# A change to a kernel

A Trainium2 kernel in raw Bass. Each change is traced through the code before it is run; then its result is given, and at the end why.

## The reference

~~~python
import numpy as np
import jax
import jax.numpy as jnp
def _softmax(x, axis=-1):
    return jax.nn.softmax(x, axis=axis)
def _gelu(x):
    return jax.nn.gelu(x, approximate=True)
def _silu(x):
    return jax.nn.silu(x)
def _sigmoid(x):
    return jax.nn.sigmoid(x)
def _layernorm(x, axis=-1, eps=1e-05):
    m = jnp.mean(x, axis=axis, keepdims=True)
    v = jnp.var(x, axis=axis, keepdims=True)
    return (x - m) / jnp.sqrt(v + eps)
def _scatter_add(tgt, idx, src, axis=0):
    return tgt.at[idx].add(src)
def _segment_sum(src, seg, n):
    return jax.ops.segment_sum(src, seg, n)
kernel_name = 'mk_adj_preln_d1_adj_r2_539ac5'
def setup_inputs(seed: int=0):
    np.random.seed(seed)
    _w = jnp.asarray
    def _rec_inputs():
        import jax
        import jax.numpy as jnp
        _gk = jax.random.key(seed)
        x = -0.0002928 + 1 * jax.random.normal(jax.random.fold_in(_gk, 1), (4096, 256), jnp.float32)
        _a = jax.random.bernoulli(jax.random.fold_in(_gk, 2), 0.00390625, (4096, 4096))
        adj = _a.astype(jnp.int32)
        return (x, adj)
    x, adj = _rec_inputs()
    def _L0_gnn_setup():
        import jax, jax.numpy as jnp
        import numpy as np
        N = 4096
        IN_F = 256
        OUT_F = 256
        ALPHA = 0.2
        NEG_INF = -9000000000000000.0
        key = jax.random.key(seed)
        k1, k2, k3, k4, k5 = jax.random.split(key, 5)
        x = jax.random.normal(k1, (N, IN_F), dtype=jnp.float32)
        adj = jax.random.randint(k2, (N, N), 0, 2, dtype=jnp.int32)
        W = jax.random.normal(k3, (OUT_F, IN_F), dtype=jnp.float32) / np.sqrt(IN_F)
        a1 = jax.random.normal(k4, (OUT_F,), dtype=jnp.float32) / np.sqrt(2 * OUT_F)
        a2 = jax.random.normal(k5, (OUT_F,), dtype=jnp.float32) / np.sqrt(2 * OUT_F)
        return {'x': x, 'adj': adj, 'W': W, 'a1': a1, 'a2': a2}
    _L0_gnn_all = _L0_gnn_setup()
    _L0_gnn_in = {k: v for k, v in _L0_gnn_all.items() if k in ('W', 'a1', 'a2')}
    del _L0_gnn_all
    return {'x': x, 'adj': adj, 'L0_gnn_W': _L0_gnn_in['W'], 'L0_gnn_a1': _L0_gnn_in['a1'], 'L0_gnn_a2': _L0_gnn_in['a2']}
def reference(x, adj, L0_gnn_W, L0_gnn_a1, L0_gnn_a2):
    import jax
    import jax.numpy as jnp
    def _L0_gnn_ref(x, adj, W, a1, a2):
        import jax, jax.numpy as jnp
        import numpy as np
        N = 4096
        IN_F = 256
        OUT_F = 256
        ALPHA = 0.2
        NEG_INF = -9000000000000000.0
        h = x @ W.T
        src = h @ a1
        dst = h @ a2
        e = jax.nn.leaky_relu(src[:, None] + dst[None, :], negative_slope=ALPHA)
        e = jnp.where(adj == 0, jnp.float32(NEG_INF), e)
        attention = jax.nn.softmax(e, axis=1)
        h_prime = attention @ h
        return h_prime
    h = jnp.maximum(_layernorm(x, axis=-1), 0.0)
    x = x + _L0_gnn_ref(h, adj, L0_gnn_W, L0_gnn_a1, L0_gnn_a2)
    return x
_drawn_inputs = setup_inputs
def setup_inputs(seed=0):
    import zlib
    import numpy as np
    out = dict(_drawn_inputs(seed))
    spreads = {}
    factors = {'L0_gnn_a1': 4.192}
    for name, (base, spread) in spreads.items():
        noise = np.random.default_rng([zlib.crc32(name.encode()), seed]).standard_normal(out[name].shape)
        drawn = base * np.exp(spread * noise) if base else spread * noise
        out[name] = jnp.asarray(drawn.astype(out[name].dtype))
    for name, factor in factors.items():
        out[name] = (out[name] * factor).astype(out[name].dtype)
    return out
~~~

## The kernel

This version passes the check below. Parts that the changes do not touch are left out, as marked.

~~~python
import concourse.bass as bass
from concourse import mybir
from contextlib import ExitStack
import math
def gat_layer(nc, x, adj, adj_t, w, w_t, a1, a2, out):
    fp32, fp16, u32 = mybir.dt.float32, mybir.dt.float16, mybir.dt.uint32
    ALU, ACT, AX = mybir.AluOpType, mybir.ActivationFunctionType, mybir.AxisListType
    P = 128
    N, F = x.shape
    T = N // P
    KC = F // P
    FW = F + 2
    FD = F + 1
    FP = F + 32
    EPS = 1e-5
    W_PARTS = (slice(0, F), slice(F, FW))
    RB = 8
    NG = T // RB
    WG = RB * P
    HALF = RB // 2
    U = 8
    Q = T // U
    R = 4
    AHEAD = 2
    LATE = 4
    CLOSING = 3
    ROWS_TOGETHER = ((0, 2), (2, 4), (4, 6), (6, 7), (7, 8))
    SOON = T - LATE
    BUSY_START, BUSY_SUMS = 1, 1
    XB = 4
    CT = 512 // P
    CW = CT * P
    PARTS = {0: ((0, 2), (2, 4), (4, 6), (6, 8)), 1: ((0, 4), (4, 8))}
    LOW_PARTS = {0: ((0, 4), (4, 8)), 1: ((0, 4), (4, 8))}
    X_CHUNKS = [(0, 2), (2, 4)] + [(a, a + XB) for a in range(XB, T, XB)]
    BATCHES = [(0, 2), (2, 4), (4, 8), (8, 12), (12, 18), (18, 24), (24, 32)]
    BATCH_OF = {t: m for m, (a, b) in enumerate(BATCHES) for t in range(a, b)}
    BY_VECTOR = [26]
    BY_SCALAR = [0, 1] + list(range(4, 14, 2)) + [15, 19, 21, 23, 24, 25, 29]
    BY_GPSIMD = [2] + list(range(3, 15, 2)) + [14, 16, 17, 18, 20, 22, 27, 28, 30, 31]
    HIGH_BY_VECTOR = []
    HIGH_BY_SCALAR = [2, 6] + list(range(14, T, 2))
    HIGH_BY_GPSIMD = [0, 4, 8, 10, 12]
    SHIFTED = [0, 2, 3, 4, 5, 6]
    KEPT_BY_VECTOR = []
    KEPT_BY_SCALAR = list(range(0, T))
    RN = 8
    RT = 8
    HN_UP = 2.0 ** 11
    W_UP = 2.0 ** 15
    P_UP = 2.0 ** 15
    H_DOWN = 2.0 ** -15
    ONE_UP = 2.0 ** 14
    DEN_LOW = 2.0 ** -6 * P_UP * ONE_UP
    DEN_TINY = 1e-30
    NEG_INF = -9e15
    SLOPE = 0.2
    GC = 4
    D_MARGIN = 1.05 * 2.0 ** 20
    H_UP = HN_UP * W_UP * H_DOWN
    NORM_TINY = 1e-36
    ctx = ExitStack()
    with ctx:
        def sb(name, shape, dt=fp32):
            return ctx.enter_context(nc.sbuf_tensor(name, shape, dt))
        def sem(name):
            return ctx.enter_context(nc.semaphore(name))
        x_sb = sb("x_sb", [P, T, F])
# ... lines 69 to 73 left out
        p_hi = sb("p_hi", [P, R, WG], fp16)
        p_lo = sb("p_lo", [P, R, WG], fp16)
        rows_sb = sb("rows_sb", [P, RB, FD])
# ... lines 77 to 95 left out
        den_scale = sb("den_scale", [P, 1])
# ... lines 97 to 118 left out
        den = sb("den", [P, T])
        inv_den = sb("inv_den", [P, T])
        c_turned = sb("c_turned", [T, P])
        den_least = sb("den_least", [P, 1])
        den_low = sb("den_low", [P, 1])
        den_is_low = sb("den_is_low", [P, 1])
# ... lines 125 to 131 left out
        c_flat = nc.dram_tensor("c_flat", [T, P], fp32, kind="Internal").ap()
        ps = ctx.enter_context(nc.psum_tensor("ps", [P, 8, 512], fp32))
# ... lines 134 to 136 left out
        TB = len(banks_t)
        LAST_IN_BANK_D_TURNED = max(t for t in range(T) if t % TB == TB - 1)
# ... lines 139 to 143 left out
        def in_halves(kept_w):
            return kept_w[:, :, 0:F].rearrange("p c (o n) -> p c o n", o=KC)
# ... lines 146 to 159 left out
        dve_step = sem("dve_step")
# ... lines 161 to 190 left out
        v_hi_gpsimd = sem("v_hi_gpsimd")
        h_kept_vector = sem("h_kept_vector")
        d_most_ready = sem("d_most_ready")
        d_all_spread = sem("d_all_spread")
        d_top_ready = sem("d_top_ready")
        d_early_ready = sem("d_early_ready")
        d_safe_ready = sem("d_safe_ready")
        c_exp_ready = sem("c_exp_ready")
        c_col_ready = sem("c_col_ready")
        s_spread = sem("s_spread")
        gp_ready = sem("gp_ready")
        v_lo_ready = sem("v_lo_ready")
        v_ones_ready = sem("v_ones_ready")
        weights_ready = sem("weights_ready")
        p_hi_ready = sem("p_hi_ready")
        p_lo_ready = sem("p_lo_ready")
        slot_free = sem("slot_free")
        rows_done = sem("rows_done")
        rows_kept = sem("rows_kept")
        den_ready = sem("den_ready")
        inv_den_ready = sem("inv_den_ready")
        out_ready = sem("out_ready")
        last_stored = sem("last_stored")
        rows_free = sem("rows_free")
        c_blocks_ready = sem("c_blocks_ready")
        c_flat_stored = sem("c_flat_stored")
        c_row_loaded = sem("c_row_loaded")
        out_stored = [sem(f"out_stored{k}") for k in range(RB)]
        low_ready = sem("low_ready")
        low_counted = sem("low_counted")
        plain_known = sem("plain_known")
        d_col_ready = sem("d_col_ready")
        d_col_turned = sem("d_col_turned")
        d_row_kept = sem("d_row_kept")
        d_flat_stored = sem("d_flat_stored")
        d_row_loaded = sem("d_row_loaded")
        stores_complete = sem("stores_complete")
# ... lines 228 to 243 left out
        out_v = out.rearrange("(t p) f -> p t f", p=P)
        edges = adj_t.bitcast(u32)
        def turned(part, t):
            ring = hnt_hi if part == "hi" else hnt_lo
            return ring[:, :, t % RT * P:(t % RT + 1) * P]
        def parts_of(table, t, m):
            k0, k1 = table[t][m]
            return slice(k0 * P, k1 * P), m == len(table[t]) - 1, m + 1
        def high_part_of(t):
            for tiles_of, ready in ((HIGH_BY_VECTOR, v_hi_vector), (HIGH_BY_SCALAR, v_hi_scalar),
                                    (HIGH_BY_GPSIMD, v_hi_gpsimd)):
                if t in tiles_of:
                    return ready, tiles_of.index(t) + 1
        def kept(t):
            for tiles_of, ready in ((KEPT_BY_VECTOR, h_kept_vector), (KEPT_BY_SCALAR, h_kept)):
                if t in tiles_of:
                    return ready, tiles_of.index(t) + 1
        def all_kept(engine):
            engine.wait_ge(h_kept, len(KEPT_BY_SCALAR))
            if KEPT_BY_VECTOR:
                engine.wait_ge(h_kept_vector, len(KEPT_BY_VECTOR))
        def in_chunks(bank):
            return ps[:, bank, 0:F].rearrange("p (c n) -> p c n", c=KC)
        block = ctx.enter_context(nc.Block())
        @block.sync
        def _(sp):
            sp.dma_start(w_nat[:], w_v).then_inc(w_nat_loaded, 16)
            for m, (t0, t1) in enumerate(X_CHUNKS):
                sp.dma_start(x_sb[:, t0:t1, :], x_v[:, t0:t1, :]).then_inc(x_loaded[m], 16)
            def load_edges(u, t, g):
                sp.dma_start(adj_sb[:, u % R, :], edges[bass.ds(t * P, P), bass.ds(g * WG, WG)])\
                  .then_inc(adj_loaded[u % R], 16)
            def load_tiles(g, q, first):
                for u in range(U):
                    if u >= R or not first:
                        sp.wait_ge(weights_ready, g * T + q * U + (u - R + 1))
                    load_edges(u, q * U + u, g)
            load_tiles(0, 0, True)
            def load_c(g):
                sp.dma_start(c_row[:, g * WG:(g + 1) * WG],
                             c_flat.rearrange("t p -> (t p)")[g * WG:(g + 1) * WG].partition_broadcast(P))\
                  .then_inc(c_row_loaded, 16)
            load_tiles(0, 1, False)
            sp.wait_ge(c_flat_stored, 16 * (P // T))
            for g in range(1, NG):
                load_c(g)
                if 1 + g < Q:
                    load_tiles(0, 1 + g, False)
            with sp.Fori(1, NG) as g:
                with sp.Fori(0, Q) as q:
                    load_tiles(g, q, False)
            for k in range(RB):
                sp.wait_ge(out_ready, (NG - 1) * RB + k + 1)
                sp.dma_start(out_v[:, (NG - 1) * RB + k, :], rows_sb[:, k, 0:F]).then_inc(last_stored, 16)
            sp.wait_ge(plain_known, 1)
            needed = sp.value_load(plain_needed[0:1, 0:1], min_val=0, max_val=1)
            with sp.If(needed > 0):
                sp.wait_ge(last_stored, 16 * RB)
                sp.sem_inc(stores_complete, 1)
                sp.wait_ge(d_row_kept, 1)
                sp.dma_start(c_flat, c_turned[:]).then_inc(d_flat_stored, 16)
                sp.wait_ge(d_flat_stored, 16)
                sp.dma_start(d_row[:], c_flat.rearrange("t p -> (t p)").partition_broadcast(P)).then_inc(d_row_loaded, 16)
                with sp.Fori(0, T) as b:
                    sp.dma_start(adj_rows, adj.bitcast(u32)[bass.ds(b * P, P), :]).then_inc(adj_rows_loaded, 16)
                    sp.wait_ge(block_out_ready, b + 1)
                    sp.dma_start(out_v[:, bass.ds(b, 1), :], rows_sb[:, 0:1, 0:F]).then_inc(block_stored, 16)
                    sp.wait_ge(block_stored, b * 16 + 16)
                    sp.sem_inc(blocks_finished, 1)
            sp.wait_ge(last_stored, 16 * RB)
        @block.gpsimd
        def _(pool):
            nc.gpsimd.memset(ones[:], 1.0).then_inc(consts_ready, 1)
            nc.gpsimd.memset(eps_sb[:], EPS / HN_UP ** 2).then_inc(consts_ready, 1)
            pool.wait_ge(consts_ready, 2)
            nc.gpsimd.affine_select(out=ident[:], in_=ones[:], compare_op=ALU.is_equal, fill=0.0,
                                    base=0, pattern=[[-1, P]], channel_multiplier=1).then_inc(consts_ready, 1)
            nc.gpsimd.memset(norm_tiny[:], NORM_TINY).then_inc(norm_tiny_ready, 1)
            pool.sem_inc(rows_free, RB)
            nc.gpsimd.memset(v_sb[:, :, 0, F:FD], ONE_UP).then_inc(v_ones_ready, 1)
            def normalise(t):
                pool.wait_ge(rstd_ready, BATCH_OF[t] + 1)
                if t >= RN:
                    pool.wait_ge(hn_turned, t - RN + 1)
                nc.gpsimd.tensor_scalar(hn_sb[:, t % RN, :], x_sb[:, t, :], moments[:, t, 0:1], rstd[:, t:t + 1],
                                        ALU.subtract, ALU.mult).then_inc(hn_gpsimd_ready, 1)
            def value_hi(t):
                pool.wait_ge(*kept(t + 1))
                nc.gpsimd.tensor_copy(v_sb[:, t:t + 2, 0, 0:F], h_sb[:, t:t + 2, 0:F]).then_inc(v_hi_gpsimd, 1)
            pool.wait_ge(norms_ready, 1)
            nc.gpsimd.tensor_scalar(wa_norm[:], norms[:, 0:1], norms[:, 1:2], W_UP ** 2, ALU.mult, ALU.mult)\
                .then_inc(pool_step, 1)
            pool.wait_ge(pool_step, 1)
            for n, factor in enumerate((-0.8, 0.8, -0.8 * H_DOWN)):
                nc.gpsimd.tensor_scalar(exp_scale[:, n:n + 1], wa_norm[:], factor / H_UP, None, ALU.mult)\
                    .then_inc(scales_ready, 1)
            pool.wait_ge(w_scale_ready, 1)
            nc.gpsimd.tensor_scalar(den_scale[:], w_scale[:, 0:1], H_UP / ONE_UP / W_UP, None, ALU.mult)\
                .then_inc(scales_ready, 1)
# ... lines 343 to 347 left out
            normalise(7)
            pool.wait_ge(wa_hi_ready, 1)
            nc.gpsimd.tensor_copy(w2_hi[:], w_hi[:, :, F + 1:FW].to_broadcast([P, KC, P])).then_inc(w2_ready, 1)
            normalise(9)
            normalise(11)
# ... lines 353 to 361 left out
            value_hi(8)
            normalise(27)
            normalise(28)
            normalise(30)
            normalise(31)
            value_hi(10)
            value_hi(12)
            pool.wait_ge(c_blocks_ready, 1)
            for b in range(P // T):
                pool.dma_start(c_flat[:, b * T:(b + 1) * T], c_blocks[b * T:(b + 1) * T, :]).then_inc(c_flat_stored, 16)
            with pool.Fori(0, NG - 1) as g:
                for k in range(RB):
                    pool.wait_ge(out_ready, g * RB + (k + 1))
                    pool.dma_start(out_v[:, bass.ds(g * RB + k, 1), :], rows_sb[:, k:k + 1, 0:F])\
                        .then_inc(out_stored[k], 16)
                for k in range(RB):
                    pool.wait_ge(out_stored[k], g * 16 + 16)
                    pool.sem_inc(rows_free, 1)
        @block.scalar
        def _(act):
            def std_of(m):
                t0, t1 = BATCHES[m]
                act.wait_ge(moments_ready, t1)
                nc.scalar.activation(std[:, t0:t1], moments[:, t0:t1, 1], ACT.Sqrt,
                                     bias=eps_sb[:, 0:1], scale=HN_UP ** -2).then_inc(std_ready, 1)
            def keep_h(t):
                act.wait_ge(h_done, t + 1)
                nc.scalar.activation(h_sb[:, t, :], ps[:, bank_h + t % 2, 0:FW], ACT.Copy, scale=H_DOWN)\
                    .then_inc(h_kept, 1)
            def normalise(t):
                act.wait_ge(shift_ready, SHIFTED.index(BATCH_OF[t]) + 1)
                if t >= RN:
                    act.wait_ge(hn_turned, t - RN + 1)
                nc.scalar.activation(hn_sb[:, t % RN, :], x_sb[:, t, :], ACT.Identity, bias=shift[:, t:t + 1],
                                     scale=rstd[:, t:t + 1]).then_inc(hn_scalar_ready, 1)
            for n, a in enumerate((a1, a2)):
                act.dma_start(a_rows[n * KC:(n + 1) * KC, :], a.rearrange("(c p) -> c p", p=P)).then_inc(a_loaded, 16)
            def split_hn_hi(t):
                act.wait_ge(hn_turned, t + 1)
                if t >= RT:
                    act.wait_ge(h_done, t - RT + 1)
                nc.scalar.activation(turned("hi", t), in_chunks(banks_t[t % TB]), ACT.Relu).then_inc(hnt_hi_ready, 1)
            def value_hi(t):
                act.wait_ge(*kept(t + 1))
                nc.scalar.activation(v_sb[:, t:t + 2, 0, 0:F], h_sb[:, t:t + 2, 0:F], ACT.Copy).then_inc(v_hi_scalar, 1)
            def exp_c(m):
                k0, k1 = PARTS[0][m]
                bank, column = bank_s + k0 // CT, k0 % CT * P
                act.wait_ge(c_bias_ready, 1)
                act.wait_ge(s_spread, k0 // CT + 1)
                nc.scalar.activation(c_row[:, k0 * P:k1 * P], ps[:, bank, column:column + (k1 - k0) * P], ACT.Exp,
                                     bias=exp_bias[:, 0:1], scale=exp_scale[:, 0:1]).then_inc(c_exp_ready, 1)
            def hi_part(t, m):
                part, last, count = parts_of(PARTS, t, m)
                act.wait_ge(gp_ready, 1)
                if last:
                    act.wait_ge(weights_ready, t + 1)
                else:
                    act.wait_ge(part_weights_ready[t], count)
                nc.scalar.activation(p_hi[:, t, part], p_sb[:, t, part], ACT.Copy, scale=p_scale[:, t:t + 1])\
                    .then_inc(p_hi_ready if last else part_hi_ready[t], 1)
            def exp_gp(tiles, n):
                act.wait_ge(gp_args_ready, n)
                nc.scalar.activation(gp[:, :, tiles], gp_args[:, :, tiles], ACT.Exp).then_inc(gp_ready, 1)
            def split_hi(u, t, n):
                act.wait_ge(weights_ready, n + (u + 1))
                act.wait_ge(slot_free, n + (u + 1))
                nc.scalar.activation(p_hi[:, u % R, :], p_sb[:, u % R, :], ACT.Copy, scale=p_scale[:, bass.ds(t, 1)])\
                    .then_inc(p_hi_ready, 1)
# ... lines 431 to 443 left out
            act.wait_ge(w_scale_ready, 1)
            nc.scalar.activation(in_halves(w_hi)[:, 0], w_in_psum[:, 0], ACT.Copy, scale=w_scale[:, 0:1]).then_inc(w_hi_ready, 1)
            act.wait_ge(w_turned, 2)
            act.wait_ge(w_scale_ready, 1)
            nc.scalar.activation(in_halves(w_hi)[:, 1], w_in_psum[:, 1], ACT.Copy, scale=w_scale[:, 0:1]).then_inc(w_hi_ready, 1)
            act.wait_ge(w_turned, KC)
            act.wait_ge(wa_scale_ready, 1)
            nc.scalar.activation(w_hi[:, :, F:FW], wa_in_psum, ACT.Copy, scale=wa_scale[:, 0:1]).then_inc(wa_hi_ready, 1)
            normalise(0)
            std_of(1)
# ... lines 454 to 593 left out
            split_hi(7, 31, 24)
            def keep_rows(g):
                for k in range(RB):
                    act.wait_ge(rows_free, g * RB + (k + 1))
                    act.wait_ge(rows_done, g * RB + (k + 1))
                    nc.scalar.activation(rows_sb[:, k, :], ps[:, k, 0:FD], ACT.Copy).then_inc(rows_kept, 1)
                act.sem_inc(slot_free, 1)
            def tiles_later(g, ahead):
                for u in range(U):
                    if u == ahead:
                        keep_rows(g - 1)
                    split_hi(u, u, g * T)
                with act.Fori(1, Q) as q:
                    for u in range(U):
                        split_hi(u, q * U + u, g * T + q * U)
            tiles_later(1, 1)
            with act.Fori(2, NG) as g:
                tiles_later(g, AHEAD)
            act.wait_ge(plain_known, 1)
            needed = act.value_load(plain_needed[0:1, 0:1], min_val=0, max_val=1)
            with act.If(needed > 0):
                act.wait_ge(d_col_turned, 1)
                nc.scalar.activation(c_turned[:], ps[0:T, 0, 0:P], ACT.Copy).then_inc(d_row_kept, 1)
                with act.Fori(0, T) as b:
                    act.wait_ge(scores_ready, b + 1)
                    nc.scalar.activation(scores, scores, ACT.Exp, bias=row_max[:, 1:2], accum_out=row_sum[:])\
                        .then_inc(exp_ready, 1)
        @block.vector
        def _(dve):
            steps = [0]
            def link(instruction):
                steps[0] += 1
                instruction.then_inc(dve_step, 1)
                dve.wait_ge(dve_step, steps[0])
            def stats_of(t):
                for m, (t0, _) in enumerate(X_CHUNKS):
                    if t == t0:
                        dve.wait_ge(x_loaded[m], 16)
                nc.vector.bn_stats(stats[:, t, :], x_sb[:, t, :]).then_inc(stats_ready, 1)
            def gather(t):
                dve.wait_ge(stats_ready, t + 1)
                nc.vector.bn_aggr(moments[:, t, :], stats[:, t, :]).then_inc(moments_ready, 1)
            def rstd_of(m):
                dve.wait_ge(std_ready, m + 1)
                batch = slice(*BATCHES[m])
                nc.vector.reciprocal(rstd[:, batch], std[:, batch]).then_inc(rstd_ready, 1)
            def shift_of(m):
                batch = slice(*BATCHES[m])
                dve.wait_ge(rstd_ready, m + 1)
                nc.vector.scalar_tensor_tensor(out=shift[:, batch], in0=moments[:, batch, 0], scalar=-1.0,
                                               in1=rstd[:, batch], op0=ALU.mult, op1=ALU.mult).then_inc(shift_ready, 1)
            def split_hn_lo(t):
                dve.wait_ge(hnt_hi_ready, t + 1)
                nc.vector.scalar_tensor_tensor(out=turned("lo", t), in0=in_chunks(banks_t[t % TB]), scalar=0.0,
                                               in1=turned("hi", t), op0=ALU.max, op1=ALU.subtract)\
                    .then_inc(hnt_lo_ready, 1)
            def normalise(t):
                dve.wait_ge(rstd_ready, BATCH_OF[t] + 1)
                if t >= RN:
                    dve.wait_ge(hn_turned, t - RN + 1)
                nc.vector.tensor_scalar(hn_sb[:, t % RN, :], x_sb[:, t, :], moments[:, t, 0:1], rstd[:, t:t + 1],
                                        ALU.subtract, ALU.mult).then_inc(hn_vector_ready, 1)
            def value_lo(t):
                dve.wait_ge(*high_part_of(t))
                nc.vector.tensor_tensor(v_sb[:, t:t + 2, 1, 0:F], h_sb[:, t:t + 2, 0:F], v_sb[:, t:t + 2, 0, 0:F], ALU.subtract)\
                    .then_inc(v_lo_ready, 1)
            def weights_part(t, m):
                part, last, _ = parts_of(PARTS, t, m)
                dve.wait_ge(c_exp_ready, len([e for _, e in PARTS[0] if e <= PARTS[t][m][1]]))
                if m == 0:
                    dve.wait_ge(gp_ready, 1)
                    dve.wait_ge(adj_loaded[t], 16)
                nc.vector.scalar_tensor_tensor(out=p_sb[:, t, part], in0=c_row[:, part], scalar=g_col[:, t:t + 1],
                                               in1=adj_sb[:, t, part], op0=ALU.max, op1=ALU.min)\
                    .then_inc(weights_ready if last else part_weights_ready[t], 1)
            def low_part(t, m):
                part, last, count = parts_of(LOW_PARTS, t, m)
                k1 = LOW_PARTS[t][m][1]
                if last:
                    dve.wait_ge(p_hi_ready, t + 1)
                else:
                    n = [i for i, (_, e) in enumerate(PARTS[t]) if e == k1][0]
                    dve.wait_ge(part_hi_ready[t], n + 1)
                nc.vector.scalar_tensor_tensor(out=p_lo[:, t, part], in0=p_sb[:, t, part], scalar=p_scale[:, t:t + 1],
                                               in1=p_hi[:, t, part], op0=ALU.mult, op1=ALU.subtract)\
                    .then_inc(p_lo_ready if last else part_lo_ready[t], 1)
            def edge_weights(u, t, loads, g):
                dve.wait_ge(adj_loaded[u % R], loads)
                nc.vector.scalar_tensor_tensor(out=p_sb[:, u % R, :], in0=c_row[:, bass.ds(g * WG, WG)],
                                               scalar=g_col[:, bass.ds(t, 1)], in1=adj_sb[:, u % R, :],
                                               op0=ALU.max, op1=ALU.min).then_inc(weights_ready, 1)
            def split_lo(u, t, n):
                dve.wait_ge(p_hi_ready, n + (u + 1))
                nc.vector.scalar_tensor_tensor(out=p_lo[:, u % R, :], in0=p_sb[:, u % R, :], scalar=p_scale[:, bass.ds(t, 1)],
                                               in1=p_hi[:, u % R, :], op0=ALU.mult, op1=ALU.subtract)\
                    .then_inc(p_lo_ready, 1)
# ... lines 690 to 697 left out
            dve.wait_ge(norms_ready, 1)
            nc.vector.reciprocal(w_scale[:], norms[:]).then_inc(w_scale_ready, 1)
            rstd_of(0)
            dve.wait_ge(w_scale_ready, 1)
# ... lines 702 to 822 left out
            dve.wait_ge(h_kept, SOON - 1)
            nc.vector.tensor_reduce(d_most[:], h_sb[:, 0:SOON - 1, F + 1], AX.X, ALU.max).then_inc(d_most_ready, 1)
            split_hn_lo(30)
            split_hn_lo(31)
# ... lines 827 to 830 left out
            dve.wait_ge(d_all_spread, 1)
            nc.vector.tensor_reduce(d_top[:], ps[:, bank_d, 0:LATE * P], AX.X, ALU.max).then_inc(d_top_ready, 1)
            dve.wait_ge(d_turned, 1)
            nc.vector.tensor_reduce(d_early[:], ps[:, banks_t[-1], 0:P], AX.X, ALU.max).then_inc(d_early_ready, 1)
            dve.wait_ge(d_top_ready, 1)
            dve.wait_ge(d_early_ready, 1)
            nc.vector.tensor_scalar(d_safe[:], d_top[:], d_early[:, 0:1], D_MARGIN, ALU.max, ALU.add).then_inc(d_safe_ready, 1)
            dve.wait_ge(scales_ready, 5)
            dve.wait_ge(d_safe_ready, 1)
            nc.vector.tensor_scalar(exp_bias[:], d_safe[:], exp_scale[:, 2:3], None, ALU.mult).then_inc(c_bias_ready, 1)
            dve.wait_ge(c_bias_ready, 1)
            nc.vector.tensor_scalar(gp_args[:, 0, 0:R], h_sb[:, 0:R, F + 1], exp_scale[:, 1:2],
                                    exp_bias[:, 0:1], ALU.mult, ALU.add).then_inc(g_args_ready, 1)
            dve.wait_ge(g_args_ready, 1)
            nc.vector.tensor_scalar(gp_args[:, 1, 0:R], gp_args[:, 0, 0:R], 0.25, math.log(P_UP), ALU.mult, ALU.add)\
# ... lines 846 to 858 left out
            nc.vector.tensor_scalar(gp_args[:, 0, R:T], h_sb[:, R:T, F + 1], exp_scale[:, 1:2],
                                    exp_bias[:, 0:1], ALU.mult, ALU.add).then_inc(g_args_ready, 1)
            edge_weights(2, 2, 16, 0)
            low_part(1, 1)
# ... lines 863 to 965 left out
            def group_den(g):
                dve.wait_ge(rows_kept, g * RB + RB)
                nc.vector.tensor_scalar(den[:, bass.ds(g * RB, RB)], rows_sb[:, :, F], den_scale[:, 0:1],
                                        DEN_TINY, ALU.mult, ALU.max).then_inc(den_ready, 1)
            def group_inverse(g):
                dve.wait_ge(den_ready, g + 1)
                nc.vector.reciprocal(inv_den[:, bass.ds(g * RB, RB)], den[:, bass.ds(g * RB, RB)])\
                    .then_inc(inv_den_ready, 1)
            def rows_out(g, k):
                b = g * RB + k
                dve.wait_ge(inv_den_ready, g + 1)
                nc.vector.scalar_tensor_tensor(out=rows_sb[:, k:k + 1, 0:F], in0=rows_sb[:, k:k + 1, 0:F],
                                               scalar=inv_den[:, bass.ds(b, 1)], in1=x_sb[:, bass.ds(b, 1), :],
                                               op0=ALU.mult, op1=ALU.add).then_inc(out_ready, 1)
            def tiles(g, q, first, rows):
                for u in range(U):
                    if rows and u == 0:
                        group_den(g - 1)
                    edge_weights(u, q * U + u, g * (32 * Q) + q * 32 + 16 * (u // R + 1), g)
                    if rows and u == 0:
                        group_inverse(g - 1)
                    if u > 0 or not first:
                        split_lo(u - 1, q * U + (u - 1), g * T + q * U)
                    if rows:
                        rows_out(g - 1, u)
            dve.wait_ge(c_row_loaded, 16 * (NG - 1))
            with dve.Fori(1, NG) as g:
                tiles(g, 0, True, False)
                tiles(g, 1, False, True)
                with dve.Fori(2, Q) as q:
                    tiles(g, q, False, False)
                split_lo(U - 1, T - 1, g * T + (T - U))
            for k, k1 in ROWS_TOGETHER:
                b, b1 = (NG - 1) * RB + k, (NG - 1) * RB + k1
                dve.wait_ge(rows_done, b1)
                link(nc.vector.tensor_scalar(den[:, b:b1], ps[:, k:k1, F], den_scale[:, 0:1], DEN_TINY,
                                             ALU.mult, ALU.max))
                link(nc.vector.reciprocal(inv_den[:, b:b1], den[:, b:b1]))
                if k == 0:
                    dve.wait_ge(rows_free, (NG - 1) * RB + RB)
                for n in range(k1 - k):
                    nc.vector.scalar_tensor_tensor(out=rows_sb[:, k + n, 0:F], in0=ps[:, k + n, 0:F],
                                                   scalar=inv_den[:, b + n:b + n + 1], in1=x_sb[:, b + n, :],
                                                   op0=ALU.mult, op1=ALU.add).then_inc(out_ready, 1)
            link(nc.vector.tensor_reduce(den_least[:], den[:], AX.X, ALU.min))
            nc.vector.tensor_tensor(den_is_low[:], den_least[:], den_low[:], ALU.is_lt).then_inc(low_ready, 1)
            dve.wait_ge(low_counted, 1)
            nc.vector.tensor_scalar(plain_needed[:], ps[0:1, 0, 0:1], 1.0, None, ALU.min).then_inc(plain_known, 1)
            dve.wait_ge(plain_known, 1)
            needed = dve.value_load(plain_needed[0:1, 0:1], min_val=0, max_val=1)
            with dve.If(needed > 0):
                link(nc.vector.tensor_scalar(unit[:], wa_norm[:], 1.0 / H_UP, None, ALU.mult))
                nc.vector.tensor_scalar(d_col[:], h_sb[:, :, F + 1], unit[:, 0:1], None, ALU.mult).then_inc(d_col_ready, 1)
                link(nc.vector.tensor_scalar(s_col[:], h_sb[:, :, F], unit[:, 0:1], None, ALU.mult))
                dve.wait_ge(stores_complete, 1)
                dve.wait_ge(d_row_loaded, 16)
                SCORE_STEPS = 8
                with dve.Fori(0, T) as b:
                    def ordered(step, instruction):
                        instruction.then_inc(score_step, 1)
                        dve.wait_ge(score_step, b * SCORE_STEPS + (step + 1))
                    ordered(0, nc.vector.tensor_scalar(scores, d_row[:], s_col[:, bass.ds(b, 1)], None, ALU.add))
                    ordered(1, nc.vector.scalar_tensor_tensor(out=scores, in0=scores, scalar=SLOPE, in1=scores,
                                                              op0=ALU.mult, op1=ALU.max))
                    dve.wait_ge(adj_rows_loaded, b * 16 + 16)
                    ordered(2, nc.vector.scalar_tensor_tensor(out=scores, in0=adj_rows, scalar=0.0, in1=scores,
                                                              op0=ALU.not_equal, op1=ALU.mult))
                    ordered(3, nc.vector.tensor_scalar(masks, adj_rows, 0.0, NEG_INF, ALU.is_equal, ALU.mult))
                    ordered(4, nc.vector.tensor_tensor(scores, scores, masks, ALU.add))
                    ordered(5, nc.vector.tensor_reduce(row_max[:, 0:1], scores, AX.X, ALU.max))
                    nc.vector.tensor_scalar(row_max[:, 1:2], row_max[:, 0:1], -1.0, None, ALU.mult)\
# ... lines 1037 to 1052 left out
        def _(pe):
            pe.sem_inc(slot_free, R)
            def keep_busy(bank, count):
                for _ in range(count):
                    nc.tensor.matmul(ps[:, bank, 0:P], ones[:], ones[:], start=True, stop=True)
# ... lines 1058 to 1066 left out
            def turn_w(c, o):
                out = ps[:, bank_w + c, o * P:(o + 1) * P + 2]
                beside = ident_a[:, 0:P + 2] if o else ident_a[:, 2:P + 4]
                return nc.tensor.matmul(out, w_nat[:, o, c * P:(c + 1) * P], beside, start=False, stop=(o == KC - 1))
# ... lines 1071 to 1073 left out
            pe.wait_ge(sumsq_ready, 2)
            nc.tensor.matmul(ps[:, bank_n, 0:2], ones[:], sumsq[:], start=True, stop=True).then_inc(sumsq_summed, 1)
            turn_w(0, 1).then_inc(w_turned, 1)
            turn_w(1, 0)
            turn_w(1, 1).then_inc(w_turned, 1)
            def turn(t):
                for tiles_of, ready in ((BY_VECTOR, hn_vector_ready), (BY_SCALAR, hn_scalar_ready),
                                        (BY_GPSIMD, hn_gpsimd_ready)):
                    if t in tiles_of:
                        pe.wait_ge(ready, tiles_of.index(t) + 1)
                if t >= TB:
                    pe.wait_ge(hnt_lo_ready, t - TB + 1)
                for c in range(KC):
                    last = nc.tensor.transpose(ps[:, banks_t[t % TB], c * P:(c + 1) * P],
                                               hn_sb[:, t % RN, c * P:(c + 1) * P], ident[:])
                last.then_inc(hn_turned, 1)
            def bank_of(t):
                return ps[:, bank_h + t % 2, 0:FW]
            def project_hi(t):
                pe.wait_ge(hnt_hi_ready, t + 1)
                if t >= 2:
                    pe.wait_ge(*kept(t - 2))
                if t == 0:
                    pe.wait_ge(w_hi_ready, KC)
                    pe.wait_ge(wa_hi_ready, 1)
                for c in range(KC):
                    nc.tensor.matmul(bank_of(t), turned("hi", t)[:, c, :], w_hi[:, c, 0:FW], start=(c == 0), stop=False)
            def project_w_lo(t):
                if t == 0:
                    pe.wait_ge(w_lo_ready, KC + 1)
                for c in range(KC):
                    nc.tensor.matmul(bank_of(t), turned("hi", t)[:, c, :], w_lo[:, c, 0:FW], start=False, stop=False)
            def project_lo(t):
                pe.wait_ge(hnt_lo_ready, t + 1)
                for c in range(KC):
                    last = nc.tensor.matmul(bank_of(t), turned("lo", t)[:, c, :], w_hi[:, c, 0:FW],
                                            start=False, stop=(c == KC - 1))
                last.then_inc(h_done, 1)
            def turn_s(t):
                pe.wait_ge(*kept(t))
                last = nc.tensor.transpose(ps[:, bank_s + t // CT, t % CT * P:(t % CT + 1) * P],
                                           h_sb[:, t, F:F + 1].to_broadcast([P, P]), ident[:])
                if t % CT == CT - 1:
                    last.then_inc(s_spread, 1)
            def spread_d():
                pe.wait_ge(w2_ready, 1)
                pe.wait_ge(hnt_hi_ready, T)
                a = SOON % RT * P
                for c in range(KC):
                    last = nc.tensor.matmul(ps[:, bank_d, 0:LATE * P], w2_hi[:, c, :], hnt_hi[:, c, a:a + LATE * P],
                                            start=(c == 0), stop=(c == KC - 1))
                last.then_inc(d_all_spread, 1)
            def turn_d():
                pe.wait_ge(d_part_ready, 1)
                pe.wait_ge(hnt_lo_ready, LAST_IN_BANK_D_TURNED + 1)
                nc.tensor.transpose(ps[:, banks_t[-1], 0:P], d_up[:, 0:1].to_broadcast([P, P]), ident[:]).then_inc(d_turned, 1)
# ... lines 1130 to 1267 left out
            turn_s(7)
            def product(u, t, k, part, v, start, stop):
                width = F if v else FD
                return nc.tensor.matmul(ps[:, k, 0:width], part[:, u % R, k * P:(k + 1) * P],
                                        v_sb[:, bass.ds(t, 1), v, 0:width],
                                        start=start, stop=stop, skip_group_check=True)
            def sums(u, t, n, g, first):
                pe.wait_ge(p_hi_ready, n + (u + 1))
                for k in range(RB):
                    if first:
                        pe.wait_ge(rows_kept, (g - 1) * RB + (k + 1))
                    product(u, t, k, p_hi, 0, first, False)
                    product(u, t, k, p_hi, 1, False, False)
                pe.wait_ge(p_lo_ready, n + (u + 1))
                for k in range(RB):
                    done = product(u, t, k, p_lo, 0, False, False)
                done.then_inc(slot_free, 1)
            def sums_in_parts(t):
                for m, (k0, k1) in enumerate(PARTS[t]):
# ... lines 1287 to 1291 left out
                    for k in range(k0, k1):
                        if t == 0 and k == bank_h:
                            pe.wait_ge(*kept(T - 2))
                        if t == 0 and k == bank_h + 1:
                            pe.wait_ge(*kept(T - 1))
                        product(t, t, k, p_hi, 0, t == 0, False)
                        product(t, t, k, p_hi, 1, False, False)
                for m, (k0, k1) in enumerate(LOW_PARTS[t]):
                    _, last, count = parts_of(LOW_PARTS, t, m)
                    if last:
                        pe.wait_ge(p_lo_ready, t + 1)
                    else:
                        pe.wait_ge(part_lo_ready[t], count)
                    for k in range(k0, k1):
                        done = product(t, t, k, p_lo, 0, False, False)
                done.then_inc(slot_free, 1)
            def last_sums(t, n, closing):
                for k in range(RB):
                    for u in range(U - closing, U):
                        if k == 0:
                            pe.wait_ge(p_lo_ready, n + (u + 1))
                        product(u, t + u, k, p_hi, 0, False, False)
                        product(u, t + u, k, p_hi, 1, False, False)
                        done = product(u, t + u, k, p_lo, 0, False, u == U - 1)
                        if u < U - 1 and k == RB - 1:
                            done.then_inc(slot_free, 1)
                    done.then_inc(rows_done, 1)
            def tiles(g, q, first, last, closing=2):
                n = g * T + q * U
                for u in range(U - closing if last else U):
                    sums(u, q * U + u, n, g, first and u == 0)
                if last:
                    last_sums(q * U, n, closing)
            def group(g, closing):
                tiles(g, 0, True, False)
                with pe.Fori(1, Q - 1) as q:
                    tiles(g, q, False, False)
                tiles(g, Q - 1, False, True, closing)
            pe.wait_ge(v_ones_ready, 1)
            def first_group(q, closing):
                for u in range(U - closing):
                    pe.wait_ge(v_lo_ready, q * (U // 2) + (u // 2 + 1))
                    sums(u, q * U + u, q * U, 0, False)
            for t in range(U):
                pe.wait_ge(v_lo_ready, t // 2 + 1)
                if t in PARTS:
                    sums_in_parts(t)
                else:
                    sums(t, t, 0, 0, False)
            with pe.Fori(1, Q - 1) as q:
                first_group(q, 0)
            first_group(Q - 1, 1)
            pe.wait_ge(v_lo_ready, T // 2)
            last_sums(T - U, T - U, 1)
            with pe.Fori(1, NG - 1) as g:
                group(g, 2)
            group(NG - 1, CLOSING)
            pe.wait_ge(low_ready, 1)
            nc.tensor.matmul(ps[0:1, 0, 0:1], den_is_low[:], ones[:, 0:1], start=True, stop=True).then_inc(low_counted, 1)
            pe.wait_ge(plain_known, 1)
            needed = pe.value_load(plain_needed[0:1, 0:1], min_val=0, max_val=1)
            with pe.If(needed > 0):
                pe.wait_ge(d_col_ready, 1)
                nc.tensor.transpose(ps[0:T, 0, 0:P], d_col[:], ident[:]).then_inc(d_col_turned, 1)
                with pe.Fori(0, T) as b:
                    def turn_weights(n):
                        for c in range(GC):
                            j = (n * GC + c) * P
                            last = nc.tensor.transpose(ps[:, 1 + n % 2, c * P:(c + 1) * P], scores[:, j:j + P], ident[:])
                        last.then_inc(weights_turned, 1)
                    pe.wait_ge(exp_ready, b + 1)
                    turn_weights(0)
                    for n in range(T // GC):
                        if n + 1 < T // GC:
                            turn_weights(n + 1)
                        pe.wait_ge(weights_kept, b * (T // GC) + (n + 1))
                        for c in range(GC):
                            half = 2 + 2 * (n % 2) + c // 2
                            last = nc.tensor.matmul(ps[:, 0, 0:F], rows_sb[:, half, (c % 2) * P:(c % 2 + 1) * P],
                                                    h_sb[:, n * GC + c, 0:F], start=(n + c == 0),
                                                    stop=(n * GC + c == T - 1))
                    last.then_inc(block_done, 1)
def kernel(x, adj, L0_gnn_W, L0_gnn_a1, L0_gnn_a2):
    import numpy as np
# ... lines 1376 to 1388 left out
    args = [nc.dram_tensor(name, a.shape, mybir.dt.from_np(a.dtype), kind="ExternalInput").ap()
            for name, a in arrays.items()]
    out = nc.dram_tensor("out", arrays["x"].shape, mybir.dt.float32, kind="ExternalOutput").ap()
# ... lines 1392 to 1394 left out
~~~

## The check

Each version is built for the chip and then run in the instruction-level simulator with its race detector on. The run must end, and the outputs must be finite and agree with the reference within bounds. A version can fail by a data race, a semaphore race, a deadlock, NaN or inf, wrong values, a read of memory that it has not written, or a refusal by the build. The simulator fills memory that was never written with NaN and refuses most reads of bytes that still belong to an earlier tile. The race detector takes semaphore waits and drains, with what follows from them, as order. Queue order serves between TensorE's matmuls and transposes, except in the row-tile case below; on another engine it does not order a compute instruction's write after an earlier compute instruction's read, whatever the distance. It also counts as data races, when nothing orders them, two engines on one PSUM bank and 32-partition quadrant, reads included; two matmuls from different row tiles of one tiling mode into one bank and quadrant; and two Pool instructions in which different Q7 cores both read or both write the same 16 partitions, the cores being counted from each operand's start partition. A wait on an engine's compute instruction covers its earlier compute instructions. Most reads of SBUF or PSUM bytes last written under another tensor's name are refused, padding included.

## Change 1, to the kernel above

~~~diff
--- before.py
+++ after.py
@@ -24,7 +24,7 @@
     AHEAD = 2
     LATE = 4
     CLOSING = 3
-    ROWS_TOGETHER = ((0, 2), (2, 4), (4, 6), (6, 7), (7, 8))
+    ROWS_BEFORE = (NG - 1) * RB
     SOON = T - LATE
     BUSY_START, BUSY_SUMS = 1, 1
     XB = 4
@@ -206,6 +206,7 @@
         p_lo_ready = sem("p_lo_ready")
         slot_free = sem("slot_free")
         rows_done = sem("rows_done")
+        den_summed = sem("den_summed")
         rows_kept = sem("rows_kept")
         den_ready = sem("den_ready")
         inv_den_ready = sem("inv_den_ready")
@@ -995,20 +996,31 @@
                 with dve.Fori(2, Q) as q:
                     tiles(g, q, False, False)
                 split_lo(U - 1, T - 1, g * T + (T - U))
-            for k, k1 in ROWS_TOGETHER:
+            def last_inverse(k, k1):
                 b, b1 = (NG - 1) * RB + k, (NG - 1) * RB + k1
-                dve.wait_ge(rows_done, b1)
+                dve.wait_ge(den_summed, k1)
                 link(nc.vector.tensor_scalar(den[:, b:b1], ps[:, k:k1, F], den_scale[:, 0:1], DEN_TINY,
                                              ALU.mult, ALU.max))
                 link(nc.vector.reciprocal(inv_den[:, b:b1], den[:, b:b1]))
-                if k == 0:
-                    dve.wait_ge(rows_free, (NG - 1) * RB + RB)
-                for n in range(k1 - k):
-                    nc.vector.scalar_tensor_tensor(out=rows_sb[:, k + n, 0:F], in0=ps[:, k + n, 0:F],
-                                                   scalar=inv_den[:, b + n:b + n + 1], in1=x_sb[:, b + n, :],
+            def last_rows(k, k1):
+                for n in range(k, k1):
+                    b = (NG - 1) * RB + n
+                    dve.wait_ge(rows_done, n + 1 + ROWS_BEFORE)
+                    nc.vector.scalar_tensor_tensor(out=rows_sb[:, n, 0:F], in0=ps[:, n, 0:F],
+                                                   scalar=inv_den[:, b:b + 1], in1=x_sb[:, b, :],
                                                    op0=ALU.mult, op1=ALU.add).then_inc(out_ready, 1)
+            dve.wait_ge(rows_free, (NG - 1) * RB + RB)
+            last_inverse(0, 2)
+            last_rows(0, 2)
+            last_inverse(2, 4)
+            last_rows(2, 4)
+            last_inverse(4, 6)
+            last_rows(4, 5)
+            last_inverse(6, 8)
+            last_rows(5, 6)
             link(nc.vector.tensor_reduce(den_least[:], den[:], AX.X, ALU.min))
             nc.vector.tensor_tensor(den_is_low[:], den_least[:], den_low[:], ALU.is_lt).then_inc(low_ready, 1)
+            last_rows(6, 8)
             dve.wait_ge(low_counted, 1)
             nc.vector.tensor_scalar(plain_needed[:], ps[0:1, 0, 0:1], 1.0, None, ALU.min).then_inc(plain_known, 1)
             dve.wait_ge(plain_known, 1)
@@ -1316,16 +1328,31 @@
                         if u < U - 1 and k == RB - 1:
                             done.then_inc(slot_free, 1)
                     done.then_inc(rows_done, 1)
-            def tiles(g, q, first, last, closing=2):
+            def closing_sums(t, n, closing):
+                def high_values(k):
+                    for u in range(U - closing, U):
+                        if k == 0:
+                            pe.wait_ge(p_lo_ready, n + (u + 1))
+                        product(u, t + u, k, p_hi, 0, False, False)
+                        done = product(u, t + u, k, p_lo, 0, False, False)
+                    done.then_inc(den_summed, 1)
+                def low_values(k):
+                    for u in range(U - closing, U):
+                        done = product(u, t + u, k, p_hi, 1, False, u == U - 1)
+                    done.then_inc(rows_done, 1)
+                high_values(0)
+                for k in range(1, RB):
+                    high_values(k)
+                    low_values(k - 1)
+                low_values(RB - 1)
+            def tiles(g, q, first, last, closing):
                 n = g * T + q * U
                 for u in range(U - closing if last else U):
                     sums(u, q * U + u, n, g, first and u == 0)
-                if last:
-                    last_sums(q * U, n, closing)
             def group(g, closing):
-                tiles(g, 0, True, False)
+                tiles(g, 0, True, False, closing)
                 with pe.Fori(1, Q - 1) as q:
-                    tiles(g, q, False, False)
+                    tiles(g, q, False, False, closing)
                 tiles(g, Q - 1, False, True, closing)
             pe.wait_ge(v_ones_ready, 1)
             def first_group(q, closing):
@@ -1345,7 +1372,9 @@
             last_sums(T - U, T - U, 1)
             with pe.Fori(1, NG - 1) as g:
                 group(g, 2)
+                last_sums(T - U, g * T + (T - U), 2)
             group(NG - 1, CLOSING)
+            closing_sums(T - U, (NG - 1) * T + (T - U), CLOSING)
             pe.wait_ge(low_ready, 1)
             nc.tensor.matmul(ps[0:1, 0, 0:1], den_is_low[:], ones[:, 0:1], start=True, stop=True).then_inc(low_counted, 1)
             pe.wait_ge(plain_known, 1)
~~~

### Trace

1. The diff, hunk by hunk.
- Hunk 1: `ROWS_TOGETHER` goes and `ROWS_BEFORE = (NG - 1) * RB` comes. T = 32, RB = 8, NG = 4, so it is 24.
- Hunk 2: a new semaphore, `den_summed`.
- Hunk 3 (vector): the closing loop becomes `last_inverse` (waits `den_summed`, reads `ps[:, k:k1, F]`, writes `den` and `inv_den`) and `last_rows` (waits `rows_done`, reads `ps[:, n, 0:F]`, writes `rows_sb`). The `rows_free` wait moves to the front. `last_rows(6, 8)` moves behind the `low_ready` increment.
- Hunk 4 (tensor): the new `closing_sums` splits each bank's closing matmuls into `high_values(k)` (increments `den_summed`) and `low_values(k)` (increments `rows_done`). `tiles` no longer calls `last_sums`, and `closing` is passed explicitly.
- Hunk 5 (tensor): `last_sums` is called directly for g = 1, 2, and `closing_sums` for g = 3.

2. Groups 1 and 2. Before the change, `tiles(g, Q - 1, False, True, 2)` called `last_sums(q * U, n, closing)` with q = 3, giving t = 24 and n = 32g + 24. The new call is `last_sums(T - U, g * T + (T - U), 2)`, with T − U = 24. The arguments are identical and the call sits at the same point inside the `Fori`.

3. Arguments of `closing_sums`. They are t = 24, n = 96 + 24 = 120 and closing = 3, so u runs 5, 6, 7. The waits are `p_lo_ready` ≥ 126, 127, 128. Vector increments it once per tile, 4 × 32 = 128 times, the last in `split_lo(U - 1, T - 1, ...)`. These waits can be met. `split_lo` waits on `p_hi_ready`, so `p_hi` slots 1, 2, 3 (u % 4) are written as well. Later banks are issued behind those waits.

4. Counts.
- `rows_done` gets 8 increments from each of the three `last_sums` calls, 24 in all, which agrees with `ROWS_BEFORE`. `low_values(0..7)` takes it to 25..32, and `last_rows` waits n + 25, so row n waits for `low_values(n)`.
- `den_summed` gets one increment per `high_values(k)`, values 1..8. The waits are 2, 4, 6 and 8.
- Both semaphores are incremented only from TensorE, so each value has one source.

5. Removed increments of `slot_free`. The old `last_sums` for g = 3 added two (u = 5, 6), and `closing_sums` adds none. Does scalar starve?
- The largest wait is in `split_hi(7, 31, 120)`: 128.
- Supply: 4 initial increments. Group 0 gives 31 from TensorE plus 1 from `keep_rows`, for 36. Groups 1 and 2 give 30 + 1 + 1 each, for 100. Group 3 gives 24 + 5 = 29 from `sums`, for 129.
- 128 is reached without the two removed increments, so there is no hang from this.

6. Sums. `product` has `width = F if v else FD`. The v = 0 products write columns 0..256, which include the denominator column F = 256, and the v = 1 products write columns 0..255. Each bank still receives hi×0, lo×0 and hi×1 for u = 5, 6, 7, all with `start=False`. Column 256 is complete after `high_values(k)`, so the value is right once `den_summed` passes k + 1.

7. Is bank k quiet when `last_inverse` reads it? TensorE issues H0, H1, L0, H2, L1, H3, L2, ..., H7, L6, L7, where H is `high_values` and L is `low_values`.
- `last_inverse(0, 2)` waits `den_summed` ≥ 2, which the last matmul of H1 raises. It then reads `ps[:, 0:2, F]`, banks 0 and 1, on all 128 partitions.
- The next TensorE instructions are L0, three matmuls writing `ps[:, 0, 0:256]`. `low_values` contains no wait.
- The last waits vector has passed are `rows_free` ≥ 32, `den_summed` ≥ 2 and the `p_hi_ready` wait before them. None of them covers L0, which is issued after H1. `rows_free` comes from the gpsimd stores of groups 0..2, all earlier.
- L0 is not ordered after the vector read either, since TensorE waits on nothing from vector past `p_lo_ready` ≥ 128.
- The columns are disjoint, 256 against 0..255, but the bank and all four quadrants are shared. The Trainium skill, "PSUM — Partial Sum Buffer", states that two engines on one bank and quadrant collide even at different addresses, and that guarding must go by bank, not by address. The check counts such a pair as a data race.
- The old code waited `rows_done` ≥ b1, after every matmul into those banks. That cover is gone, so this read is unordered against L0 in bank 0 and L1 in bank 1.

8. The later reads of the denominator.
- `last_inverse(2, 4)` waits `den_summed` ≥ 4 (H3) after `rows_done` ≥ 26 (L1). L2 and L3 write banks 2 and 3 uncovered.
- `last_inverse(4, 6)` meets L4 and L5 the same way.
- `last_inverse(6, 8)` follows `rows_done` ≥ 29 and `den_summed` ≥ 8 (H7). L6 and L7 remain uncovered.
- The pattern of step 7 therefore occurs four times.

9. `last_rows`. Row n waits for L(n), the last write into bank n. Later matmuls of `closing_sums` go to banks above n. `inv_den[:, b]` comes from a linked reciprocal: row 4 follows `last_inverse(4, 6)`, and rows 5, 6, 7 follow theirs. The writes to `rows_sb` stand behind `rows_free` ≥ 32, reached as 8 + 3 × 8, and behind vector's earlier `group_den(2)` chain. `out_ready` still runs 25..32 in row order, matching the sync waits `(NG - 1) * RB + k + 1`. These reads are ordered.

10. The moved `last_rows(6, 8)`. After `low_ready`, TensorE writes `ps[0:1, 0, 0:1]` in bank 0, while vector may be reading banks 6 and 7, which are different banks. The bank 0 read of row 0 precedes the instruction that raises `low_ready`, and that wait covers vector's earlier instructions. `den[:]` is fully written before the linked `tensor_reduce`. No fault arises here.

11. Build. `ps[:, k:k1, F]` over two banks was already read by the old pairs, and `(6, 8)` has the same shape. One semaphore is added to the visible list; part of the semaphore list is left out. `skip_group_check=True` stays on every product, and `stop` falls on the last v = 1 matmul of each bank.

12. Weighing. The counts close, no wait starves, and the sums are complete. The fault that remains is the missing order between vector's read of `ps[:, 0:2, F]` and the `low_values(0)` and `low_values(1)` matmuls into the same banks. It is missing on every schedule, because no semaphore links the two in either direction. The forecast is a data race, reported as a PSUM bank conflict at the first `last_inverse`.

Verdict before the run: it fails with a data race (chance of passing: 4 in 100).

### Result

The version failed with a data race.

~~~text
PsumBankConflict: PSUM bank conflict (core 0): DVE READ(ps) and the earlier PE WRITE(ps) both use PSUM bank 0, partitions 0-31, and nothing orders them: the earlier instruction is PE instruction #3295 and engine DVE is only synchronized with PE instructions through #3292.
Prior Instruction I-4996 :  PE Matmult out=[dt.float32@ps_set:[[4096, 128], [1, 256]]] in=[dt.float16@v_sb_set+18144:[[18432, 128], [1, 256]], dt.float16@p_hi_set+3072:[[4096, 128], [1, 128]]] start_tensor_calc=False stop_tensor_calc=True tile_size=(128, 128) tile_position=(0, 0)  update:S[rows_done]++1
Current Instruction I-2077 : DVE TensorScalarPtr wait:S[den_summed]>=2 out=[dt.float32@den_set+24:[[32, 128], [1, 2]]] in=[dt.float32@ps_set+256:[[4096, 128], [512, 2]], dt.float32@den_scale_set:[[1, 128], [1, 1]], 0.000000000000000000000000000001] op0=AluOpType.mult reverse0=False op1=AluOpType.max reverse1=False apply_transpose=False is_tensor_scalar_addr=False is_scalar_tensor_tensor=False is_tensor_tensor_scan=False negate_second_output=False  update:S[dve_step]++1
~~~

## Trying a fix

Step 7 found this: DVE's `den_summed` >= 2 covers PE only through #3292, while #3295, ending `low_values(0)`, writes bank 0. Step 8 lists the same slip for later banks. Each `low_values(k)` needs a wait on completion of the vector's denominator read, keeping that read early.

~~~diff
--- before.py
+++ after.py
@@ -208,4 +208,5 @@
         rows_done = sem("rows_done")
         den_summed = sem("den_summed")
+        den_read = sem("den_read")
         rows_kept = sem("rows_kept")
         den_ready = sem("den_ready")
@@ -1000,6 +1001,7 @@
                 b, b1 = (NG - 1) * RB + k, (NG - 1) * RB + k1
                 dve.wait_ge(den_summed, k1)
-                link(nc.vector.tensor_scalar(den[:, b:b1], ps[:, k:k1, F], den_scale[:, 0:1], DEN_TINY,
-                                             ALU.mult, ALU.max))
+                nc.vector.tensor_scalar(den[:, b:b1], ps[:, k:k1, F], den_scale[:, 0:1], DEN_TINY,
+                                        ALU.mult, ALU.max).then_inc(den_read, 1)
+                dve.wait_ge(den_read, k1 // 2)
                 link(nc.vector.reciprocal(inv_den[:, b:b1], den[:, b:b1]))
             def last_rows(k, k1):
@@ -1338,4 +1340,5 @@
                     done.then_inc(den_summed, 1)
                 def low_values(k):
+                    pe.wait_ge(den_read, k // 2 + 1)
                     for u in range(U - closing, U):
                         done = product(u, t + u, k, p_hi, 1, False, u == U - 1)
~~~

Each pair's denominator read now completes before either bank's `low_values`; the same count orders `den` before the reciprocal. The new risk is a cycle. Pair j waits for `den_summed` 2j + 2, raised by `high_values(2j + 1)`, which TensorE issues before `low_values(2j)`. The row reads before each pair need only lower banks' `low_values`, issued earlier too. The four counts close. Left-out lines and one more semaphore leave a small risk. Chance of passing: 92 in 100.

The patched version passed the check.

The run confirms that the `den_read` waits order the reads against the low-value matmuls; the patched version was not run on a chip. This cures the fault. "Each `low_values(k)` needs a wait" overstates it: at odd k the wait repeats the even bank's count and adds nothing. At even k the wait also orders the odd bank's matmuls, which TensorE issues later in its queue.

## Why change 1 failed

The rule comes from the check and the Trainium skill, "PSUM — Partial Sum Buffer": two engines must not use one bank and quadrant unordered, even at disjoint columns. The original kernel's `dve.wait_ge(rows_done, b1)` protected the same read.

A chip could be harmed too, where the read and the matmuls overlap in time. By the same page, such an overlap raises `PSUM_COLLISION`, and the reader can get wrong data, here the softmax denominator.

The trace in hindsight. Step 7 decided it and holds. Step 11 rested partly on left-out lines, the unseen part of the semaphore list; the run reached the simulator, so the build doubt is settled. The later collisions of step 8 are not in the message, which names only the pair in bank 0. The patched version does not have them, because the `den_read` waits order each pair's read before the `low_values` of both its banks.

To carry over. When a change lets VectorE read one column of a PSUM bank early on a new semaphore, list every matmul issued after that increment into the same bank and quadrant. Each must be ordered against the read, for example by its own wait or by one that TensorE has already passed, since disjoint columns of one bank and quadrant still collide.
